# Three rotating buffers for the split products, with the vector step and the scalar-engine step order revised to match

A Trainium2 kernel in raw Bass, reviewed for correctness before it was run.

## The reference

~~~python
import numpy as np
import jax
import jax.numpy as jnp
def _softmax(x, axis=-1):
    return jax.nn.softmax(x, axis=axis)
def _gelu(x):
    return jax.nn.gelu(x, approximate=True)
def _silu(x):
    return jax.nn.silu(x)
def _sigmoid(x):
    return jax.nn.sigmoid(x)
def _layernorm(x, axis=-1, eps=1e-05):
    m = jnp.mean(x, axis=axis, keepdims=True)
    v = jnp.var(x, axis=axis, keepdims=True)
    return (x - m) / jnp.sqrt(v + eps)
def _scatter_add(tgt, idx, src, axis=0):
    return tgt.at[idx].add(src)
def _segment_sum(src, seg, n):
    return jax.ops.segment_sum(src, seg, n)
kernel_name = 'mk_rec_standalone_d1_rec_r8_6adf0b'
def setup_inputs(seed: int=0):
    np.random.seed(seed)
    _w = jnp.asarray
    def _rec_inputs():
        import jax
        import jax.numpy as jnp
        _rk = jax.random.key(seed)
        r_x = -0.000611745 + 1.00059 * jax.random.normal(jax.random.fold_in(_rk, 1), (512, 39, 64), jnp.float32)
        return r_x
    r_x = _rec_inputs()
    def _L0_rec_setup():
        import jax, jax.numpy as jnp
        import numpy as np
        B, M, D = (1024, 39, 64)
        H1, H2 = (128, 128)
        def _cin_forward(x, Ws):
            x0 = x
            h = x
            outs = []
            for W in Ws:
                h = jnp.einsum('bid,bjd,ijh->bhd', x0, h, W)
                outs.append(h)
            out = jnp.concatenate(outs, axis=1)
            return out.sum(axis=-1)
        key = jax.random.key(seed)
        kx, k0, k1 = jax.random.split(key, 3)
        x = jax.random.normal(kx, (B, M, D), dtype=jnp.float32)
        W0 = jax.random.uniform(k0, (M, M, H1), minval=-0.05, maxval=0.05, dtype=jnp.float32)
        W1 = jax.random.uniform(k1, (M, H1, H2), minval=-0.05, maxval=0.05, dtype=jnp.float32)
        return {'x': x, 'W0': W0, 'W1': W1}
    _L0_rec_all = _L0_rec_setup()
    _L0_rec_in = {k: v for k, v in _L0_rec_all.items() if k in ('W0', 'W1')}
    del _L0_rec_all
    return {'r_x': r_x, 'L0_rec_W0': _L0_rec_in['W0'], 'L0_rec_W1': _L0_rec_in['W1']}
def reference(r_x, L0_rec_W0, L0_rec_W1):
    import jax
    import jax.numpy as jnp
    def _L0_rec_ref(x, W0, W1):
        import jax, jax.numpy as jnp
        import numpy as np
        B, M, D = (1024, 39, 64)
        H1, H2 = (128, 128)
        def _cin_forward(x, Ws):
            x0 = x
            h = x
            outs = []
            for W in Ws:
                h = jnp.einsum('bid,bjd,ijh->bhd', x0, h, W)
                outs.append(h)
            out = jnp.concatenate(outs, axis=1)
            return out.sum(axis=-1)
        return _cin_forward(x, (W0, W1))
    y = _L0_rec_ref(r_x, L0_rec_W0, L0_rec_W1)
    return y
_drawn_inputs = setup_inputs
def setup_inputs(seed=0):
    import zlib
    import numpy as np
    out = dict(_drawn_inputs(seed))
    spreads = {}
    factors = {}
    for name, (base, spread) in spreads.items():
        noise = np.random.default_rng([zlib.crc32(name.encode()), seed]).standard_normal(out[name].shape)
        drawn = base * np.exp(spread * noise) if base else spread * noise
        out[name] = jnp.asarray(drawn.astype(out[name].dtype))
    for name, factor in factors.items():
        out[name] = (out[name] * factor).astype(out[name].dtype)
    return out
~~~

## The kernel before

This version passed the check below.

~~~python
from contextlib import ExitStack
import concourse.bass as bass
from concourse import mybir
F32 = mybir.dt.float32
F32R = mybir.dt.float32r
ALU = mybir.AluOpType
PRODUCTS = [(0, 2), (2, 4), (4, 0), (0, 1), (2, 3), (1, 3)]
OFFSETS = [[19, 22, 31, 15, 27], [14, 15, 28, 9, 19], [29, 1, 12, 30, 14]]
EXTRA_START = [0, 0, 13, 13, 26]
THIRD = 13
SMALL_PAIRS = (11, 3, 2)
SMALL_SQUARES = [(24, 15), (11, 2)]
LOAD_GROUPS = [(0, 2), (4,), (1, 3)]
FULL = [0, 1]
SPLIT = [2, 3, 4, 5]
LONE = 5
def pair_places(fields):
    extra = 128 - 3 * fields
    groups = [[((k + offset[r]) % fields, (k + offset[s]) % fields) for r, s in PRODUCTS]
              for offset in OFFSETS for k in range(fields)]
    extras = [[(EXTRA_START[r] + m, EXTRA_START[s] + m) for r, s in PRODUCTS[:LONE]] for m in range(extra)]
    first, thirds, width = SMALL_PAIRS
    small = [((first + m * THIRD + e) % fields, (first + (m + 1) * THIRD + e) % fields)
             for m in range(thirds) for e in range(width)]
    small += [(start + m, start + m) for start, n in SMALL_SQUARES for m in range(n)]
    every = [frozenset(pair) for row in groups + extras for pair in row] + [frozenset(pair) for pair in small]
    assert len(every) == len(set(every)) == fields * (fields + 1) // 2
    return groups, extras, small
def cin_kernel(nc: bass.Bass, x_fields: bass.AP, x_small: bass.AP, x_dims: bass.AP, w_groups: bass.AP, w_extras: bass.AP,
               w_small: bass.AP, w1: bass.AP, out: bass.AP):
    P, PAIRS, FIELDS = x_dims.shape
    HID = w1.shape[2]
    DIM = P // 2
    COLS = 2 * PAIRS * DIM
    STEP = 1024
    STEP_B = STEP // DIM
    STEPS = COLS // STEP
    BANK = 512
    SUBS = STEP // BANK
    PAIRS_B = STEP_B // 2
    PER_BANK = PAIRS_B // 2
    ROUND = P // STEP_B
    ROUNDS = STEPS // ROUND
    NT = 5
    EXTRA = P - 3 * FIELDS
    SMALL = w_small.shape[1]
    SMALL_MIXED = SMALL_PAIRS[1] * SMALL_PAIRS[2]
    NS = len(SPLIT)
    TILES = len(FULL) + NS + 1
    GW = 48
    ONES = FIELDS
    PIECE_STEPS = 4
    PIECE_PAIRS = PIECE_STEPS * PAIRS_B
    QUAD = 32
    BATCH_STEPS = P // QUAD
    W1_PARTS = 3
    assert FIELDS % W1_PARTS == 0
    SQUARE_TILES = [t for t, (r, s) in enumerate(PRODUCTS[:LONE]) if EXTRA_START[r] == EXTRA_START[s]]
    MIXED_TILES = SQUARE_TILES[0]
    assert SQUARE_TILES == list(range(MIXED_TILES, LONE))
    ctx = ExitStack()
    with ctx:
        def sb(name, shape, dt=F32):
            return ctx.enter_context(nc.sbuf_tensor(name, shape, dt))
        def sem(name):
            return ctx.enter_context(nc.semaphore(name))
        operands = sb("operands", [P, 2, NT, STEP])
        small_operands = sb("small_operands", [P, 2, 2, STEP])
        products = sb("products", [P, len(FULL) + 2, STEP])
        full_prod = products[:, 0:len(FULL), :]
        split_prod = products[:, len(FULL):len(FULL) + 2, :]
        split_hi = sb("split_hi", [P, NS, STEP], F32R)
        split_lo = sb("split_lo", [P, NS, STEP], F32R)
        small_prod = sb("small_prod", [P, STEP])
        small_hi = sb("small_hi", [P, STEP], F32R)
        small_lo = sb("small_lo", [P, STEP], F32R)
        small_parts = sb("small_parts", [3 * QUAD, STEP], F32R)
        h1 = sb("h1", [P, STEP])
        h1_t = sb("h1_t", [P, PAIRS_B, HID])
        x_turned = sb("x_turned", [P, 2, PIECE_PAIRS, FIELDS])
        x_diag = sb("x_diag", [P, PAIRS_B, 2 * GW])
        gram = sb("gram", [P, FIELDS + 1, P])
        w1_sb = sb("w1_sb", [P, FIELDS, HID])
        first_prod = w1_sb[:, :, :].rearrange("p i h -> p (i h)")[:, 0:NS * STEP].rearrange("p (t c) -> p t c", t=NS)
        w_full = sb("w_full", [P, len(PRODUCTS), HID])
        w_hi = sb("w_hi", [P, NS, HID], F32R)
        w_lo = sb("w_lo", [P, NS, HID], F32R)
        w_small_sum = sb("w_small_sum", [QUAD, HID])
        w_small_parts = sb("w_small_parts", [3 * QUAD, HID], F32R)
        w_back = gram[:, 0:len(PRODUCTS), :]
        w_small_back = gram[0:QUAD, len(PRODUCTS), :]
        ident = sb("ident", [P, P])
        out_sb = sb("out_sb", [P, 2 * HID])
        def bank(name):
            return ctx.enter_context(nc.psum_tensor(name, [P, BANK], F32))
        acc = [[bank(f"acc{p}{s}") for s in range(SUBS)] for p in range(2)]
        h1_t_ps = bank("h1_t_ps")
        out_ps = bank("out_ps")
        gram_ps = [bank("gram_ps0"), bank("gram_ps1")]
        zeroed = sem("zeroed")
        small_zeroed = sem("small_zeroed")
        second_zeroed = sem("second_zeroed")
        ident_zeroed = sem("ident_zeroed")
        ident_ready = sem("ident_ready")
        diag_zeroed = sem("diag_zeroed")
        diag_ready = sem("diag_ready")
        w_first_loaded = sem("w_first_loaded")
        w_loaded = sem("w_loaded")
        w_small_loaded = sem("w_small_loaded")
        w_summed = sem("w_summed")
        w_small_summed = sem("w_small_summed")
        w_hi_ready = sem("w_hi_ready")
        w_lo_ready = sem("w_lo_ready")
        w_small_hi_ready = sem("w_small_hi_ready")
        w_small_lo_ready = sem("w_small_lo_ready")
        w1_loaded = sem("w1_loaded")
        operands_loaded = [[sem(f"operands{''.join(map(str, tiles))}_loaded{p}") for p in range(2)]
                           for tiles in LOAD_GROUPS]
        small_operands_loaded = [sem("small_operands_loaded0"), sem("small_operands_loaded1")]
        x_turned_loaded = [sem("x_turned_loaded0"), sem("x_turned_loaded1")]
        full_ready = sem("full_ready")
        first_ready = sem("first_ready")
        split_ready = sem("split_ready")
        hi_ready = sem("hi_ready")
        lo_ready = sem("lo_ready")
        small_ready = sem("small_ready")
        small_hi_ready = sem("small_hi_ready")
        small_lo_ready = sem("small_lo_ready")
        small_parts_ready = sem("small_parts_ready")
        tile_done = sem("tile_done")
        h1_ready = sem("h1_ready")
        x_diag_ready = sem("x_diag_ready")
        h1_transposed = sem("h1_transposed")
        h1_t_ready = sem("h1_t_ready")
        gram_done = sem("gram_done")
        gram_ready = sem("gram_ready")
        round_done = sem("round_done")
        round_copied = sem("round_copied")
        out_stored = sem("out_stored")
        ORDER = [("full", 0), ("split", 0), ("split", 1), ("small", 0), ("split", 2), ("split", 3), ("full", 1)]
        FIRST_ORDER = [("full", j) for j in range(len(FULL))] + [("split", j) for j in range(NS)] + [("small", 0)]
        def place(s, what):
            return (ORDER if s else FIRST_ORDER).index(what)
        def tiles_through(n, s, what):
            return n * TILES + place(s, what) + 1
        def load_group_dmas(tiles):
            return 3 * len(tiles) + sum(EXTRA_START.index(EXTRA_START[r]) == r for r in tiles)
        def loads_through(n, s, dmas):
            return (n - s % 2) * (8 * dmas) + 16 * dmas
        def batch(n, s):
            return (s // BATCH_STEPS) % 2, (n - s % (2 * BATCH_STEPS)) * 8 + 16 * BATCH_STEPS
        assert ROUND == 2 * BATCH_STEPS
        block = ctx.enter_context(nc.Block())
        def rows_for(row, rows, c0, times):
            return x_fields[row:row + rows, bass.ds(c0, STEP)].unsqueeze(1).broadcast_to((rows, times, STEP))
        def load_weights(eng, done, tiles):
            for dst, way, mixed in ((w_full, 0, LONE), (w_back, 1, MIXED_TILES)):
                some = slice(tiles.start, min(tiles.stop, mixed))
                eng.dma_start(dst[0:3 * FIELDS, tiles, :], w_groups[way, :, tiles, :]).then_inc(done, 16)
                eng.dma_start(dst[3 * FIELDS:P, some, :], w_extras[way, :, some, :]).then_inc(done, 16)
        @block.gpsimd
        def _(pool):
            load_weights(pool, w_first_loaded, slice(0, 1))
            nc.gpsimd.memset(ident[:, :], 0.0).then_inc(ident_zeroed, 1)
            pool.wait_ge(ident_zeroed, 1)
            nc.gpsimd.affine_select(out=ident[:, :], in_=ident[:, :], compare_op=ALU.not_equal, fill=1.0, base=0,
                                    pattern=[[-1, P]], channel_multiplier=1).then_inc(ident_ready, 1)
            pool.wait_ge(small_zeroed, 3)
            pool.dma_start(w_small_sum[0:SMALL, :], w_small[0]).then_inc(w_small_loaded, 16)
            pool.dma_start(w_small_back[0:SMALL_MIXED, :], w_small[1, 0:SMALL_MIXED, :]).then_inc(w_small_loaded, 16)
            nc.gpsimd.memset(small_operands[:, 1, :, :], 0.0).then_inc(second_zeroed, 1)
            nc.gpsimd.memset(x_diag[:, :, :], 0.0).then_inc(diag_zeroed, 1)
            pool.wait_ge(diag_zeroed, 1)
            nc.gpsimd.memset(x_diag[0:DIM, :, ONES:ONES + 1], 1.0).then_inc(diag_ready, 1)
            nc.gpsimd.memset(x_diag[DIM:P, :, GW + ONES:GW + ONES + 1], 1.0).then_inc(diag_ready, 1)
            def load_piece(q, parity):
                pool.dma_start(x_turned[:, parity, :, :],
                               x_dims[:, bass.ds(q * (2 * PIECE_PAIRS) + parity * PIECE_PAIRS, PIECE_PAIRS), :])\
                    .then_inc(x_turned_loaded[parity], 16)
            last = len(LOAD_GROUPS) - 1
            pool.wait_ge(operands_loaded[last][1], loads_through(1, 1, load_group_dmas(LOAD_GROUPS[last])))
            load_piece(0, 0)
            pool.wait_ge(x_diag_ready, 2)
            load_piece(0, 1)
            for part in range(W1_PARTS):
                pool.wait_ge(x_diag_ready, 4 * (part + 1))
                i0 = part * (FIELDS // W1_PARTS)
                pool.dma_start(w1_sb[:, i0:i0 + FIELDS // W1_PARTS, :],
                               w1[i0:i0 + FIELDS // W1_PARTS].rearrange("i j h -> j i h")).then_inc(w1_loaded, 16)
            with pool.Fori(1, ROUNDS) as q:
                for parity in range(2):
                    pool.wait_ge(x_diag_ready, q * (2 * ROUND) + 2 * ((parity + 1) * PIECE_STEPS - ROUND))
                    load_piece(q, parity)
        @block.sync
        def _(sp):
            def load_group(n, s, group):
                if s >= 2:
                    sp.wait_ge(full_ready, (n - 1) * len(FULL))
                if s == 2:
                    sp.wait_ge(first_ready, NS)
                done = operands_loaded[group][s % 2]
                c0 = n * STEP
                for r in LOAD_GROUPS[group]:
                    for g in range(3):
                        a = OFFSETS[g][r]
                        sp.dma_start(operands[g * FIELDS:(g + 1) * FIELDS, s % 2, r, :],
                                     x_fields[a:a + FIELDS, bass.ds(c0, STEP)]).then_inc(done, 16)
                    if EXTRA_START.index(EXTRA_START[r]) == r:
                        same = EXTRA_START.count(EXTRA_START[r])
                        sp.dma_start(operands[3 * FIELDS:P, s % 2, r:r + same, :],
                                     rows_for(EXTRA_START[r], EXTRA, c0, same)).then_inc(done, 16)
            def load_small(n, s):
                turn, quad = (s // BATCH_STEPS) % 2, s % BATCH_STEPS
                sp.dma_start(small_operands[quad * QUAD:quad * QUAD + SMALL, turn, :, :],
                             x_small[:, :, bass.ds(n * STEP, STEP)]).then_inc(small_operands_loaded[turn], 16)
            def load_step(n, s, small=True):
                for group in range(len(LOAD_GROUPS)):
                    load_group(n, s, group)
                if small:
                    if s >= BATCH_STEPS and s % BATCH_STEPS == 0:
                        sp.wait_ge(small_ready, n)
                    load_small(n + BATCH_STEPS, s + BATCH_STEPS)
            load_step(0, 0, small=False)
            sp.wait_ge(small_zeroed, 3)
            for s in range(BATCH_STEPS):
                load_small(s, s)
            load_step(1, 1, small=False)
            load_step(2, 2, small=False)
            sp.wait_ge(second_zeroed, 1)
            for s in range(3):
                load_small(BATCH_STEPS + s, BATCH_STEPS + s)
            with sp.Fori(0, ROUNDS - 1) as q:
                for s in range(3, ROUND + 3):
                    load_step(q * ROUND + s, s)
            for s in range(3, ROUND):
                load_step((ROUNDS - 1) * ROUND + s, s, small=s < ROUND - BATCH_STEPS)
        @block.vector
        def _(dve):
            nc.vector.memset(w_full[:, 1:, :], 0.0).then_inc(zeroed, 1)
            nc.vector.memset(w_back[:, 1:, :], 0.0).then_inc(zeroed, 1)
            nc.vector.memset(w_small_sum[:, :], 0.0).then_inc(small_zeroed, 1)
            nc.vector.memset(w_small_back, 0.0).then_inc(small_zeroed, 1)
            nc.vector.memset(small_operands[:, 0, :, :], 0.0).then_inc(small_zeroed, 1)
            dve.wait_ge(w_first_loaded, 64)
            nc.vector.tensor_tensor(w_full[:, 0, :], w_full[:, 0, :], w_back[:, 0, :], ALU.add).then_inc(w_summed, 1)
            def sum_weights():
                dve.wait_ge(w_loaded, 64)
                nc.vector.tensor_tensor(w_full[:, 1:, :], w_full[:, 1:, :], w_back[:, 1:, :], ALU.add)\
                    .then_inc(w_summed, 1)
            def sum_small_weights():
                dve.wait_ge(w_small_loaded, 32)
                nc.vector.tensor_tensor(w_small_sum[:, :], w_small_sum[:, :], w_small_back, ALU.add)\
                    .then_inc(w_small_summed, 1)
            def split_weights():
                dve.wait_ge(w_hi_ready, 1)
                nc.vector.tensor_tensor(w_lo[:, :, :], w_full[:, SPLIT[0]:SPLIT[0] + NS, :], w_hi[:, :, :].bitcast(F32),
                                        ALU.subtract).then_inc(w_lo_ready, 1)
            def split_small_weights():
                dve.wait_ge(w_small_hi_ready, 2)
                nc.vector.tensor_tensor(w_small_parts[QUAD:2 * QUAD, :], w_small_sum[:, :],
                                        w_small_parts[0:QUAD, :].bitcast(F32), ALU.subtract).then_inc(w_small_lo_ready, 1)
            def product(n, s, t):
                r, u = PRODUCTS[t]
                return operands[:, s % 2, r, :], operands[:, s % 2, u, :]
            def full(n, s, j):
                if s >= 1:
                    dve.wait_ge(tile_done, tiles_through(n - 1, s - 1, ("full", j)))
                a, b = product(n, s, FULL[j])
                nc.vector.tensor_tensor(full_prod[:, j, :], a, b, ALU.mult).then_inc(full_ready, 1)
            def split(n, s, j):
                if s >= 2 or j >= 2:
                    dve.wait_ge(lo_ready, (n - 1) * NS + max(j - 1, 0))
                a, b = product(n, s, SPLIT[j])
                nc.vector.tensor_tensor(split_prod[:, j % 2, :], a, b, ALU.mult).then_inc(split_ready, 1)
            def low(n, s, j):
                dve.wait_ge(hi_ready, (n - 1) * NS + j + 1)
                nc.vector.tensor_tensor(split_lo[:, j, :], split_prod[:, j % 2, :], split_hi[:, j, :].bitcast(F32),
                                        ALU.subtract).then_inc(lo_ready, 1)
            def small(n, s):
                turn, loaded = batch(n, s)
                dve.wait_ge(small_operands_loaded[turn], loaded)
                if s >= BATCH_STEPS:
                    dve.wait_ge(small_parts_ready, n)
                nc.vector.tensor_tensor(small_prod[:, :], small_operands[:, turn, 0, :], small_operands[:, turn, 1, :],
                                        ALU.mult).then_inc(small_ready, BATCH_STEPS)
            def small_low(n, s):
                dve.wait_ge(small_hi_ready, n + BATCH_STEPS)
                nc.vector.tensor_tensor(small_lo[:, :], small_prod[:, :], small_hi[:, :].bitcast(F32), ALU.subtract)\
                    .then_inc(small_lo_ready, BATCH_STEPS)
            def await_operands(n, s, group):
                dve.wait_ge(operands_loaded[group][s % 2], loads_through(n, s, load_group_dmas(LOAD_GROUPS[group])))
            def step(n, s):
                await_operands(n, s, 0)
                full(n, s, 0)
                await_operands(n, s, 1)
                split(n, s, 0)
                await_operands(n, s, 2)
                split(n, s, 1)
                if s % BATCH_STEPS == 0:
                    small(n, s)
                low(n, s, 0)
                split(n, s, 2)
                low(n, s, 1)
                split(n, s, 3)
                if s % BATCH_STEPS == 0:
                    small_low(n, s)
                low(n, s, 2)
                low(n, s, 3)
                full(n, s, 1)
            def product_first(j):
                a, b = product(0, 0, SPLIT[j])
                nc.vector.tensor_tensor(first_prod[:, j, :], a, b, ALU.mult).then_inc(first_ready, 1)
            def first_step():
                await_operands(0, 0, 0)
                full(0, 0, 0)
                await_operands(0, 0, 1)
                full(0, 0, 1)
                product_first(0)
                sum_weights()
                await_operands(0, 0, 2)
                for j in range(1, NS):
                    product_first(j)
                split_weights()
                sum_small_weights()
                small(0, 0)
                split_small_weights()
                small_low(0, 0)
            first_step()
            step(1, 1)
            with dve.Fori(0, ROUNDS - 1) as q:
                for s in range(2, ROUND + 2):
                    step(q * ROUND + s, s)
            for s in range(2, ROUND):
                step((ROUNDS - 1) * ROUND + s, s)
        @block.scalar
        def _(act):
            act.wait_ge(zeroed, 2)
            load_weights(act, w_loaded, slice(1, len(PRODUCTS)))
            act.wait_ge(w_summed, 2)
            nc.scalar.copy(w_hi[:, :, :], w_full[:, SPLIT[0]:SPLIT[0] + NS, :]).then_inc(w_hi_ready, 1)
            def high(n, s, j):
                act.wait_ge(split_ready, (n - 1) * NS + j + 1)
                if s >= 1:
                    act.wait_ge(tile_done, tiles_through(n - 1, s - 1, ("split", j)))
                nc.scalar.copy(split_hi[:, j, :], split_prod[:, j % 2, :]).then_inc(hi_ready, 1)
            def take_h1(n, s):
                act.wait_ge(tile_done, n * TILES)
                if s >= 2:
                    act.wait_ge(h1_transposed, 2 * (n - 1))
                for sub in range(SUBS):
                    nc.scalar.copy(h1[:, sub * BANK:(sub + 1) * BANK], acc[(s - 1) % 2][sub][:, :]).then_inc(h1_ready, 1)
            def spread_x(n, s):
                piece, in_piece = divmod((s - 1) % ROUND, PIECE_STEPS)
                if s == 1:
                    act.wait_ge(diag_ready, 2)
                if in_piece == 0:
                    act.wait_ge(x_turned_loaded[piece], (n - s) * (16 // ROUND) + 16 * ((s - 1) // ROUND + 1))
                if s >= 2:
                    act.wait_ge(gram_done, 2 * (n - 1))
                for parity in range(2):
                    lo = parity * DIM
                    nc.scalar.copy(x_diag[lo:lo + DIM, :, parity * GW:parity * GW + FIELDS],
                                   x_turned[lo:lo + DIM, piece, in_piece * PAIRS_B:(in_piece + 1) * PAIRS_B, :])\
                        .then_inc(x_diag_ready, 1)
            def take_h1_t(n, s, half):
                act.wait_ge(h1_transposed, 2 * n - 1 + half)
                nc.scalar.copy(h1_t[:, half * PER_BANK:(half + 1) * PER_BANK, :],
                               h1_t_ps[:, :].rearrange("p (t j) -> p t j", j=HID)).then_inc(h1_t_ready, 1)
            def take_gram(n, s, half):
                act.wait_ge(gram_done, 2 * n - 1 + half)
                b0 = (s - 1) % ROUND * STEP_B + half * PAIRS_B
                src = gram_ps[half][:, 0:PAIRS_B * GW].rearrange("j (b c) -> j b c", c=GW)[:, :, 0:FIELDS + 1]
                dst = gram[:, :, b0:b0 + PAIRS_B].rearrange("j i b -> j b i")
                nc.scalar.copy(dst, src).then_inc(gram_ready, 1)
            def take_round(q):
                act.wait_ge(round_done, q + 1)
                nc.scalar.copy(out_sb[:, :], out_ps[:, 0:2 * HID]).then_inc(round_copied, 1)
                act.wait_ge(round_copied, q + 1)
                act.dma_start(out[bass.ds(q * P, P), :], out_sb[:, :]).then_inc(out_stored, 16)
            def small_high(n, s):
                act.wait_ge(small_ready, n + BATCH_STEPS)
                if s >= BATCH_STEPS:
                    act.wait_ge(small_lo_ready, n)
                nc.scalar.copy(small_hi[:, :], small_prod[:, :]).then_inc(small_hi_ready, BATCH_STEPS)
            def small_step(n, s):
                quad = slice(s % BATCH_STEPS * QUAD, (s % BATCH_STEPS + 1) * QUAD)
                if s >= 1:
                    act.wait_ge(tile_done, tiles_through(n - 1, s - 1, ("small", 0)))
                for at in (0, QUAD):
                    nc.scalar.copy(small_parts[at:at + QUAD, :], small_prod[quad, :])
                act.wait_ge(small_lo_ready, n - s % BATCH_STEPS + BATCH_STEPS)
                nc.scalar.copy(small_parts[2 * QUAD:3 * QUAD, :], small_lo[quad, :].bitcast(F32))\
                    .then_inc(small_parts_ready, 1)
            def step(n, s, q=None, lag=True, ahead=True):
                if lag:
                    take_h1(n, s)
                    spread_x(n, s)
                if ahead:
                    high(n + 1, s + 1, 0)
                if lag:
                    take_h1_t(n, s, 0)
                if ahead:
                    high(n + 1, s + 1, 1)
                if s == ROUND + 1:
                    take_round(q)
                if lag:
                    take_h1_t(n, s, 1)
                if ahead and (s + 1) % BATCH_STEPS == 0:
                    small_high(n + 1, s + 1)
                if ahead:
                    high(n + 1, s + 1, 2)
                if lag:
                    take_gram(n, s, 0)
                if ahead:
                    high(n + 1, s + 1, 3)
                    small_step(n + 1, s + 1)
                if lag:
                    take_gram(n, s, 1)
                if s == ROUND + 1:
                    act.wait_ge(out_stored, q * 16 + 16)
            act.wait_ge(w_small_summed, 1)
            for at in (0, 2 * QUAD):
                nc.scalar.copy(w_small_parts[at:at + QUAD, :], w_small_sum[:, :]).then_inc(w_small_hi_ready, 1)
            small_high(0, 0)
            small_step(0, 0)
            step(0, 0, lag=False)
            step(1, 1)
            with act.Fori(0, ROUNDS - 1) as q:
                for s in range(2, ROUND + 2):
                    step(q * ROUND + s, s, q)
            for s in range(2, ROUND + 1):
                step((ROUNDS - 1) * ROUND + s, s, ahead=s < ROUND - 1)
            take_round(ROUNDS - 1)
            act.wait_ge(out_stored, ROUNDS * 16)
        @block.tensor
        def _(pe):
            def add(n, s, what, passes):
                first, last = place(s, what) == 0, place(s, what) == TILES - 1
                if first and s >= 2:
                    pe.wait_ge(h1_ready, 2 * (n - 1))
                for p, (w, z) in enumerate(passes):
                    for sub in range(SUBS):
                        done = nc.tensor.matmul(acc[s % 2][sub][:, :], w, z[:, sub * BANK:(sub + 1) * BANK],
                                                start=first and p == 0, stop=last and p == len(passes) - 1)
                done.then_inc(tile_done, 1)
            def full(n, s, j):
                pe.wait_ge(full_ready, n * len(FULL) + j + 1)
                add(n, s, ("full", j), [(w_full[:, FULL[j], :], full_prod[:, j, :])])
            def split(n, s, j):
                pe.wait_ge(lo_ready, (n - 1) * NS + j + 1)
                hi, lo = split_hi[:, j, :], split_lo[:, j, :]
                add(n, s, ("split", j), [(w_hi[:, j, :], hi), (w_hi[:, j, :], lo), (w_lo[:, j, :], hi)])
            def small(n, s):
                pe.wait_ge(small_parts_ready, n + 1)
                add(n, s, ("small", 0), [(w_small_parts[:, :], small_parts[:, :])])
            def turn_h1(n, s, half):
                if half == 0:
                    pe.wait_ge(h1_ready, 2 * n)
                if s >= 2 or half:
                    pe.wait_ge(h1_t_ready, 2 * (n - 1) + half)
                for t in range(PER_BANK):
                    c0 = half * BANK + t * P
                    done = nc.tensor.transpose(h1_t_ps[:, t * P:(t + 1) * P], h1[:, c0:c0 + P], ident[:, :])
                done.then_inc(h1_transposed, 1)
            def sum_gram(n, s, half):
                pe.wait_ge(h1_t_ready, 2 * n - 1 + half)
                pe.wait_ge(x_diag_ready, 2 * n)
                if s >= 2:
                    pe.wait_ge(gram_ready, 2 * (n - 1) - 1 + half)
                for t in range(PER_BANK):
                    pair = half * PER_BANK + t
                    done = nc.tensor.matmul(gram_ps[half][:, t * 2 * GW:(t + 1) * 2 * GW], h1_t[:, pair, :],
                                            x_diag[:, pair, :], start=True, stop=True)
                done.then_inc(gram_done, 1)
            def end_round(n):
                pe.wait_ge(w1_loaded, 16 * W1_PARTS)
                pe.wait_ge(gram_ready, 2 * n)
                nc.tensor.transpose(out_ps[:, 0:HID], gram[:, ONES, :], ident[:, :])
                for i in range(FIELDS):
                    done = nc.tensor.matmul(out_ps[:, HID:2 * HID], gram[:, i, :], w1_sb[:, i, :],
                                            start=i == 0, stop=i == FIELDS - 1)
                done.then_inc(round_done, 1)
            def first_step():
                pe.wait_ge(w_summed, 1)
                full(0, 0, 0)
                pe.wait_ge(w_summed, 2)
                full(0, 0, 1)
                for j in range(NS):
                    pe.wait_ge(first_ready, j + 1)
                    add(0, 0, ("split", j), [(w_full[:, SPLIT[j], :], first_prod[:, j, :])])
                pe.wait_ge(w_lo_ready, 1)
                pe.wait_ge(w_small_lo_ready, 1)
                small(0, 0)
            def step(n, s):
                full(n, s, 0)
                split(n, s, 0)
                split(n, s, 1)
                turn_h1(n, s, 0)
                if s == ROUND + 1:
                    end_round(n - 1)
                small(n, s)
                turn_h1(n, s, 1)
                split(n, s, 2)
                sum_gram(n, s, 0)
                split(n, s, 3)
                sum_gram(n, s, 1)
                full(n, s, 1)
            first_step()
            pe.wait_ge(ident_ready, 1)
            step(1, 1)
            with pe.Fori(0, ROUNDS - 1) as q:
                for s in range(2, ROUND + 2):
                    step(q * ROUND + s, s)
                pe.wait_ge(round_copied, q + 1)
            for s in range(2, ROUND):
                step((ROUNDS - 1) * ROUND + s, s)
            for half in range(2):
                turn_h1(STEPS, ROUND, half)
            for half in range(2):
                sum_gram(STEPS, ROUND, half)
            end_round(STEPS)
def kernel(r_x, L0_rec_W0, L0_rec_W1):
    import numpy as _np
    import concourse.bacc as _bacc
    from concourse import mybir as _mybir
    from concourse.bass_utils import run_bass_kernel_spmd as _run
    x, w0, w1 = (_np.asarray(a) for a in (r_x, L0_rec_W0, L0_rec_W1))
    batch, fields, dim = x.shape
    by_field = x.transpose(1, 0, 2).reshape(fields, batch * dim)
    groups, extras, small = (_np.array(pairs) for pairs in pair_places(fields))
    def both_ways(pairs):
        return _np.stack([w0[pairs[..., 0], pairs[..., 1]], w0[pairs[..., 1], pairs[..., 0]]])
    laid_out = (("x_fields", _np.concatenate([by_field, by_field])),
                ("x_small", by_field[small]),
                ("x_dims", x.reshape(batch // 2, 2, fields, dim).transpose(1, 3, 0, 2).reshape(2 * dim, batch // 2, fields)),
                ("w_groups", both_ways(groups)), ("w_extras", both_ways(extras)), ("w_small", both_ways(small)),
                ("w1", w1))
    nc = _bacc.Bacc("TRN2", target_bir_lowering=False, num_devices=1)
    arrays, args = {}, []
    for name, a in laid_out:
        a = _np.ascontiguousarray(a)
        arrays[f"in_{name}"] = a
        args.append(nc.dram_tensor(f"in_{name}", a.shape, _mybir.dt.from_np(a.dtype), kind="ExternalInput").ap())
    out_shape = (batch, w0.shape[2] + w1.shape[2])
    args.append(nc.dram_tensor("out", out_shape, _mybir.dt.float32, kind="ExternalOutput").ap())
    cin_kernel(nc, *args)
    r = _run(nc, [arrays], core_ids=[0])
    return r.results[0]["out"]
~~~

## The change

The change gives the split products three rotating places where there were two. The reuse waits and the indices in `split`, `low` and `high` are rewritten in terms of `SPLIT_PLACES`. The scalar engine's step is regrouped: both `take_h1_t` halves stand earlier around the first two high copies, and the round's output copy follows them.

~~~diff
--- before.py
+++ after.py
@@ -52,8 +52,9 @@
     PIECE_STEPS = 4
     PIECE_PAIRS = PIECE_STEPS * PAIRS_B
     QUAD = 32
     BATCH_STEPS = P // QUAD
+    SPLIT_PLACES = 3
     W1_PARTS = 3
     assert FIELDS % W1_PARTS == 0
     SQUARE_TILES = [t for t, (r, s) in enumerate(PRODUCTS[:LONE]) if EXTRA_START[r] == EXTRA_START[s]]
     MIXED_TILES = SQUARE_TILES[0]
@@ -65,11 +66,11 @@
         def sem(name):
             return ctx.enter_context(nc.semaphore(name))
         operands = sb("operands", [P, 2, NT, STEP])
         small_operands = sb("small_operands", [P, 2, 2, STEP])
-        products = sb("products", [P, len(FULL) + 2, STEP])
+        products = sb("products", [P, len(FULL) + SPLIT_PLACES, STEP])
         full_prod = products[:, 0:len(FULL), :]
-        split_prod = products[:, len(FULL):len(FULL) + 2, :]
+        split_prod = products[:, len(FULL):, :]
         split_hi = sb("split_hi", [P, NS, STEP], F32R)
         split_lo = sb("split_lo", [P, NS, STEP], F32R)
         small_prod = sb("small_prod", [P, STEP])
         small_hi = sb("small_hi", [P, STEP], F32R)
@@ -267,15 +268,15 @@
                     dve.wait_ge(tile_done, tiles_through(n - 1, s - 1, ("full", j)))
                 a, b = product(n, s, FULL[j])
                 nc.vector.tensor_tensor(full_prod[:, j, :], a, b, ALU.mult).then_inc(full_ready, 1)
             def split(n, s, j):
-                if s >= 2 or j >= 2:
-                    dve.wait_ge(lo_ready, (n - 1) * NS + max(j - 1, 0))
+                if s >= 2 or j >= SPLIT_PLACES:
+                    dve.wait_ge(lo_ready, (n - 1) * NS + max(j + 1 - SPLIT_PLACES, 0))
                 a, b = product(n, s, SPLIT[j])
-                nc.vector.tensor_tensor(split_prod[:, j % 2, :], a, b, ALU.mult).then_inc(split_ready, 1)
+                nc.vector.tensor_tensor(split_prod[:, j % SPLIT_PLACES, :], a, b, ALU.mult).then_inc(split_ready, 1)
             def low(n, s, j):
                 dve.wait_ge(hi_ready, (n - 1) * NS + j + 1)
-                nc.vector.tensor_tensor(split_lo[:, j, :], split_prod[:, j % 2, :], split_hi[:, j, :].bitcast(F32),
+                nc.vector.tensor_tensor(split_lo[:, j, :], split_prod[:, j % SPLIT_PLACES, :], split_hi[:, j, :].bitcast(F32),
                                         ALU.subtract).then_inc(lo_ready, 1)
             def small(n, s):
                 turn, loaded = batch(n, s)
                 dve.wait_ge(small_operands_loaded[turn], loaded)
@@ -290,8 +291,9 @@
             def await_operands(n, s, group):
                 dve.wait_ge(operands_loaded[group][s % 2], loads_through(n, s, load_group_dmas(LOAD_GROUPS[group])))
             def step(n, s):
                 await_operands(n, s, 0)
+                full(n, s, 0)
                 full(n, s, 0)
                 await_operands(n, s, 1)
                 split(n, s, 0)
                 await_operands(n, s, 2)
@@ -341,9 +343,9 @@
             def high(n, s, j):
                 act.wait_ge(split_ready, (n - 1) * NS + j + 1)
                 if s >= 1:
                     act.wait_ge(tile_done, tiles_through(n - 1, s - 1, ("split", j)))
-                nc.scalar.copy(split_hi[:, j, :], split_prod[:, j % 2, :]).then_inc(hi_ready, 1)
+                nc.scalar.copy(split_hi[:, j, :], split_prod[:, j % SPLIT_PLACES, :]).then_inc(hi_ready, 1)
             def take_h1(n, s):
                 act.wait_ge(tile_done, n * TILES)
                 if s >= 2:
                     act.wait_ge(h1_transposed, 2 * (n - 1))
@@ -394,18 +396,17 @@
             def step(n, s, q=None, lag=True, ahead=True):
                 if lag:
                     take_h1(n, s)
                     spread_x(n, s)
-                if ahead:
-                    high(n + 1, s + 1, 0)
                 if lag:
                     take_h1_t(n, s, 0)
                 if ahead:
+                    high(n + 1, s + 1, 0)
                     high(n + 1, s + 1, 1)
+                if lag:
+                    take_h1_t(n, s, 1)
                 if s == ROUND + 1:
                     take_round(q)
-                if lag:
-                    take_h1_t(n, s, 1)
                 if ahead and (s + 1) % BATCH_STEPS == 0:
                     small_high(n + 1, s + 1)
                 if ahead:
                     high(n + 1, s + 1, 2)
~~~

## The check

The check is the build for the chip, then a run in the instruction-level simulator with its race detector on. The run must end, and the outputs must be finite and agree with the reference within bounds. The ways it can end:

A. it passes
B. a data race: two accesses to the same memory (SBUF, PSUM or DRAM) that nothing orders, a PSUM bank conflict among them
C. a semaphore race: a wait that different increments can meet, or an increment or clear that is not ordered with a wait and can change what the wait sees
D. deadlock or hang: instructions wait on each other for ever, whether the build finds the cycle, the simulator stops, or the run times out
E. NaN or inf turns up in an output or on the way
F. wrong values: finite, but they differ from the reference by more than the check allows
G. a read of memory that was never written or still holds another tile's data, or an access out of bounds
H. the build refuses the kernel: no space, an operand or instruction that the hardware rules do not allow, or a check of the builder such as low-precision accumulation
I. the chip stops the program with an error

## The review, before the run

**Sizes.** COLS is 32768, STEPS 32, ROUND 8 and ROUNDS 4. `products` grows from 16384 to 20480 bytes per partition. All SBUF tensors then sum to about 198400 bytes, under the roughly 208 KiB that the Trainium skill's SBUF page gives as usable on trn2. PSUM is unchanged at 8 banks.

**Split places: safe.** The places for j = 0..3 are 0, 1, 2, 0.
- `split(n, s, 3)` reuses place 0 and waits for `lo_ready` at (n-1)*4+1, which is `low(n, s, 0)`. That low itself follows the high copy.
- `split(n, s, 0..2)` wait for (n-1)*4, so every low of the previous step is done.
- In step 1, only j = 3 needs a wait and has one: `j >= SPLIT_PLACES`.
- All three users of the buffer index with `j % SPLIT_PLACES`.

**Scalar order: safe.**
- `take_h1_t(n, s, 0)` needs `turn_h1` half 0. PE reaches it after two splits whose high copies were issued in the previous scalar step.
- `take_h1_t(n, s, 1)` needs `turn_h1` half 1, which needs half 0 copied and `small(n)`; both come earlier.
- At s = ROUND+1, PE runs `end_round` before `turn_h1` half 1. Its `gram_ready` count of 2*(n-1) comes from the previous scalar step.
- `take_round` still precedes `take_gram`, so `gram` is not overwritten while `end_round` reads it. No cycle appears.

**`full_ready`: least trust.** The vector `step` now has two consecutive `full(n, s, 0)` calls. Each writes `full_prod[:, 0, :]` and does `.then_inc(full_ready, 1)`. Counting `full(n, s, 1)`, a step adds 3, but every consumer still counts `len(FULL)` = 2.

`first_step` brings the semaphore to 2. In step 1 the first `full` makes it 3, the duplicate 4 and `full(1, 1, 1)` 5.

- PE `full(1, 1, 0)` waits `full_ready >= 3`, which the first write meets. The duplicate then writes the same SBUF bytes. Its only wait is `tile_done >= tiles_through(0, 0, ("full", 0))` = 1, which is step 0's matmul. Nothing orders the duplicate against PE's step 1 read of `full_prod[:, 0, :]`.
- The two vector writes to `full_prod[:, 0, :]` have no wait between them either.
- PE `full(1, 1, 1)` waits for 4, which the duplicate meets. The real product for `full_prod[:, 1, :]` is increment 5, so that read and write are unordered too.
- PE `full(2, 2, 0)` waits for 5, which step 1's last product meets. PE may therefore read place 0 before step 2 has written it. The surplus grows by one per step.

The same count guards operand reuse: `sp.wait_ge(full_ready, (n - 1) * len(FULL))`. For n = 3 it waits for 4, which used to mean that all of step 1 was done. Now it passes after the duplicate, while step 1's splits and `full(1, 1, 1)` still have to read `operands[:, 1, ...]`. The DMAs for step 3 overwrite that half.

By the same slip, loads of two steps can be in flight on one `operands_loaded` semaphore. The vector wait on group 1 of step 1 could then count increments of step 3, which is a semaphore race. It follows from the same overrun, but the data accesses in step 1 conflict at least as early.

**Hang?** Extra increments only release waits sooner, and the second `full` repeats a wait that is already met. No wait becomes unreachable.

**Numerics and reads.** The duplicate product is the same value, so it is harmless as arithmetic. Stale products and overwritten operands would give finite wrong sums if the run got that far. `full_prod` is written in `first_step`, so no NaN fill is expected.

The duplicate call breaks an ordering that the race detector follows, on the first pass through `step(1, 1)`.

Chances: A 2%, B 80%, C 9%, D 2%, E 0%, F 5%, G 1%, H 1%, I 0%.

Forecast: B.

## The result

The version failed with a data race.

~~~text
RaceCondition: Single-core race (core 0)
WRITE(products) without proper synchronization with prior op WRITE(products) which is DVE instruction #19, but this WRITE is only synchronized with DVE instructions through #16.
Prior Instruction I-1040 : DVE TensorTensor wait:S[tile_done]>=1 out=[dt.float32@products_set:[[5120, 128], [1, 1024]]] in=[dt.float32@operands_set+5120:[[10240, 128], [1, 1024]], dt.float32@operands_set+7168:[[10240, 128], [1, 1024]]] op=AluOpType.mult  update:S[full_ready]++1
Current Instruction I-1042 : DVE TensorTensor wait:S[tile_done]>=1 out=[dt.float32@products_set:[[5120, 128], [1, 1024]]] in=[dt.float32@operands_set+5120:[[10240, 128], [1, 1024]], dt.float32@operands_set+7168:[[10240, 128], [1, 1024]]] op=AluOpType.mult  update:S[full_ready]++1
Prior Instruction Traceback:
  File
~~~

## The repair

A later version passed the same check. Against the failing version:

~~~diff
--- before.py
+++ after.py
@@ -293,7 +293,6 @@
             def step(n, s):
                 await_operands(n, s, 0)
                 full(n, s, 0)
-                full(n, s, 0)
                 await_operands(n, s, 1)
                 split(n, s, 0)
                 await_operands(n, s, 2)
~~~

## Why

**The cause.** The change adds a second `full(n, s, 0)` right after the first one in the vector engine's `step`. Both calls run `nc.vector.tensor_tensor(full_prod[:, j, :], a, b, ALU.mult).then_inc(full_ready, 1)` with j = 0. They therefore write the same bytes one after the other.

**Placing the report.**
- Both instructions write `products_set` with no offset, a row of 5120 (five places of 1024) and 1024 columns. That is `full_prod[:, 0, :]`.
- They read operands at +5120 and +7168. One parity of `operands` is NT * STEP = 5120 elements, so these are parity 1, rows 0 and 2, which is `PRODUCTS[0]`.
- The wait `tile_done>=1` is `tiles_through(0, 0, ("full", 0))` = 0 + 0 + 1. This is `step(1, 1)`, before any loop.

**Where 19 and 16 come from.** Count vector instructions in code order from one, leaving waits out.
- Five memsets and the first weight sum are 1 to 6.
- In `first_step`, `full` takes 7 and 8, `product_first(0)` 9, the second weight sum 10, and the other first products 11 to 13.
- `split_weights` is 14, the small weight sum 15, `small(0, 0)` 16, `split_small_weights` 17 and `small_low(0, 0)` 18.
- The first `full(1, 1, 0)` is 19, and its repeat comes next.

The newest vector instruction whose completion has come back to this engine is 16. `small_low` waits on `small_hi_ready`, which the scalar engine raises only after waiting on `small_ready`. The repeat's own wait, `tile_done>=1`, is met by the tensor engine's step 0 matmul. The newest vector instruction that matmul had waited for is 7, through `full_ready` at 1. Nothing tells the repeat that 19 has finished, which is what the message says.

Without the repeat, the next write of place 0 waits on `tile_done` for a matmul that itself waited on `full_ready`. The chain through the tensor engine orders the two writes. The repeat uses the same threshold as its twin, so it has no such link.

**The wider damage.** The repeat also adds a third increment per step to `full_ready`, while the tensor engine counts `n * len(FULL) + j + 1` and the sync engine `(n - 1) * len(FULL)`. The semaphore reaches 4 at the repeat in step 1. That releases the matmul of `full_prod[:, 1, :]` and the step 3 operand loads too early. The run stopped at the write pair, so these conflicts were not reported.

**The repair.** It deletes the second call and nothing else. That removes the unordered write and brings `full_ready` back to two increments per step, so it cures the fault and does not merely silence the check. The three split places, the `SPLIT_PLACES` waits and the new scalar order all remain in the version that passed, so they do not cause the failure by themselves.

**Not settled.** The evidence does not show which conflict would have come next, or whether the outputs would have been wrong without the detector.

## On a chip

The reported pair alone writes the same product twice, so it would do little harm as long as the operands are unchanged. The surplus on `full_ready` could do real harm, because matmuls may read a place before its new product and DMAs may overwrite operands still in use, giving wrong sums that depend on timing. This rests on counting the code and was not run on a chip.

## The review in hindsight

The review was right: it noticed the two consecutive `full(n, s, 0)` calls and counted `full_ready` per step: "a step adds 3, but every consumer still counts `len(FULL)` = 2." It also placed the failure in the first pass through `step(1, 1)`, where the message's operands and wait put it.

Its order differs from the tool's, though both conflicts follow from the code. The pair that the tool stopped on appears only as a follow-on: "The two vector writes to `full_prod[:, 0, :]` have no wait between them either." The review led with the tensor engine's read against the repeat. The write pair needs no count at all, since both calls carry the same `tile_done` threshold and stand next to each other in one instruction stream.

The split-place rotation and the scalar reorder were judged safe, and the passing repair keeps both.

## What to carry to other kernels

When a change touches an engine's step body, count the increments each step gives to every semaphore and compare them with the thresholds on every engine that waits on it. One extra producer call can let later waits on that semaphore pass early. Two writes to the same bytes on the vector engine still need a completion wait or an explicit drain between them under the race detector, and a wait that the first write had already met does not count. In a change with several parts, check each part on its own as well as together, because the deliberate ones may be sound while a stray line breaks the run.
